# A change to a kernel

A Trainium2 kernel in raw Bass. Each change is traced through the code before it is run; then its result is given, and at the end why.

## The inputs

From the reference program:

~~~python
kernel_name = 'mk_vit_tower_cls_d1_tok_img4096_r4_7762e8'
~~~

The reference program's inputs, by name, type and shape:

~~~text
x: float32 [32, 128, 64, 2]
cls_tok: float32 [1, 1, 1024]
L0_tok_log_dt: float32 [128, 2]
L0_tok_Lambda: float32 [64, 2]
L0_attn_wq: float32 [1024, 1024]
L0_attn_wk: float32 [256, 1024]
L0_attn_wv: float32 [256, 1024]
L0_attn_wo: float32 [1024, 1024]
L0_ffn_bases: int8 [4, 1024, 1024]
L0_ffn_alphas: float32 [4, 1024, 1]
~~~

## The kernel

This version passes the check below. Parts that the changes do not touch are left out, as marked.

~~~python
import math
from contextlib import ExitStack
import numpy as np
import concourse.bass as bass
from concourse import mybir
F32 = mybir.dt.float32
F32R = mybir.dt.float32r
BF16 = mybir.dt.bfloat16
I8 = mybir.dt.int8
ALU = mybir.AluOpType
ACT = mybir.ActivationFunctionType
AX = mybir.AxisListType
P = 128
NB = 32
T = 128
D = 1024
NS = 64
IC = D // P
HD = 32
GROUPS = 4
KVW = 256
QKV = D + 2 * KVW
NA, NBT = 4, 256
NC, ND = 16, 16
EPS_TOK = 1e-7
EPS_LN = 1e-5
TWO_PI = 2.0 * math.pi
MAGIC = 1.5 * 2.0**23
TURN = 6.283185
NEG = -1.0e30
def host_constants():
    half = np.arange(P) // NS
    c = {}
    e = np.concatenate([ND * np.arange(NC), np.arange(ND), NBT * np.arange(NA)])
    c["exps"] = np.tile(e.astype(np.float32), (P, 1))
# ... lines 36 to 38 left out
    c["ident"] = np.eye(P, dtype=np.float32)
    q, k = np.arange(T)[:, None], np.arange(T)[None, :]
    c["mask"] = np.where(k <= q, 0.0, NEG).astype(np.float32)
    inv = 1.0 / 10000.0 ** (np.arange(0, HD, 2, dtype=np.float32) / HD)
    f = np.arange(T + 1, dtype=np.float32)[:, None] * inv[None, :].astype(np.float32)
    emb = np.concatenate([f, f], axis=-1)[1:]
    cos, sin = np.cos(emb).T, np.sin(emb).T
    sin = np.concatenate([-sin[: HD // 2], sin[HD // 2:]])
    c["rope"] = np.concatenate([np.tile(cos, (4, 1)), np.tile(sin, (4, 1))], axis=1).astype(np.float32)
    return c
def need(engine, semaphore, value):
    if not (isinstance(value, int) and value <= 0):
        engine.wait_ge(semaphore, value)
def hold(engine, passed):
    engine.sem_inc(passed, 1)
def position_tables(nc, mem, io):
    OB = D // P
    NK = 4
    NP = 3
    with ExitStack() as ctx:
        sb = lambda n, s, d=F32: ctx.enter_context(nc.sbuf_tensor(n, s, d))
        sem = lambda n: ctx.enter_context(nc.semaphore(n))
        H = P
# ... lines 62 to 81 left out
        F = sb("F", [P, 2, H])
        identf = sb("t_ident", [P, P])
        identb = sb("t_identb", [P, P], BF16)
        alpha = [sb(f"alpha{i}", [P, OB * NK]) for i in range(NP)]
        alpha_part = sb("alpha_part", [P, OB * NK, NP], BF16)
        base8 = [sb(f"base8_{i}", [P, NK, D], I8) for i in range(2)]
        base16 = [sb(f"base16_{i}", [P, NK, D], BF16) for i in range(2)]
# ... lines 89 to 92 left out
        pW = [ctx.enter_context(nc.psum_tensor(f"t_pW{i}", [P, IC // 2, P], F32)) for i in range(4)]
# ... lines 94 to 125 left out
        def _(sp):
            sp.dma_start(logdt[:], io["log_dt"].partition_broadcast(P)).then_inc(loaded, 16)
            for half in range(2):
                sp.dma_start(lam[NS * half:NS * half + NS, :], io["Lambda"]).then_inc(loaded, 16)
            sp.dma_start(exps[:], io["exps"]).then_inc(loaded, 16)
            sp.dma_start(shifts[:], io["shifts"]).then_inc(loaded, 16)
            sp.dma_start(alpha[0][:], io["alphas"]).then_inc(alpha_loaded, 16)
            sp.dma_start(identf[:], io["ident"]).then_inc(alpha_loaded, 16)
            def load_wo(n):
                need(sp, wo_low, n - 1)
                sp.dma_start(wo_in[n % 2][:], io["wo"][:, n, :]).then_inc(wo_loaded[n % 2], 16)
            for n in range(2):
                sp.dma_start(base8[n][:], io["bases"][:, n]).then_inc(base_loaded[n], 16)
            for n in range(2):
                load_wo(n)
            def store_parts(n):
                for q in range(2):
                    sp.wait_ge(wf_low, 2 * n + q + 1)
                    for k, name in enumerate(("wfh", "wfl")):
                        dst = io[name][:, 4 * q:4 * q + 4, n * P:(n + 1) * P]
                        sp.dma_start(dst, wf_parts[q][k][:].bitcast(F32)).then_inc(wf_stored[q], 16)
            for n in range(OB):
                if n + 2 >= OB:
                    half = slice(NS * (n % 2), NS * (n % 2) + NS)
                    other = slice(NS * (1 - n % 2), NS * (1 - n % 2) + NS)
                    sp.dma_start(mem["w1"][half], io["W"][half]).then_inc(mem["w_loaded"], 16)
                    sp.dma_start(mem["w2"][half], io["W"][other]).then_inc(mem["w_loaded"], 16)
                sp.wait_ge(wo_low, n + 1)
                for k, name in enumerate(("woh", "wol")):
                    sp.dma_start(io[name][:, n, :], wo_parts[n % 2][k][:].bitcast(F32)).then_inc(wo_stored[n % 2], 16)
                if n + 2 < OB:
                    load_wo(n + 2)
                store_parts(n)
            for i in range(2):
                sp.wait_ge(wo_stored[i], 16 * OB)
                sp.wait_ge(wf_stored[i], 32 * OB)
        @block.tensor
        def _(pe):
            def step(n, i, u):
                pe.wait_ge(cast, n + 1)
                pe.wait_ge(diag_ready, n + 1)
                for q in range(2):
                    need(pe, wf_low, 2 * n + q - 3)
                    for c in range(IC // 2):
                        col = (IC // 2 * q + c) * P
                        for k in range(NK):
                            for part in range(NP):
                                last = nc.tensor.matmul(pW[2 * u + q][:, c, :], base16[u][:, k, col:col + P],
                                                        diag[u][:, NP * k + part, :],
                                                        start=(k + part == 0), stop=(k == NK - 1 and part == NP - 1))
                    last.then_inc(wf_ready, 1)
            for u in range(2):
                step(u, 0, u)
            with pe.Fori(1, OB // 2) as i:
                for u in range(2):
                    step(2 * i + u, i, u)
        @block.gpsimd
        def _(pool):
            n = [0]
            def link(ins):
                n[0] += 1
                ins.then_inc(pool_chain, 1)
                pool.wait_ge(pool_chain, n[0])
            G_ = nc.gpsimd
# ... lines 190 to 195 left out
            def diagonal(b):
                need(pool, wf_ready, 2 * (b - 1))
                v = alpha_part[:, NK * b:NK * (b + 1), :].rearrange("p k r -> p (k r)")
                nc.gpsimd.tensor_tensor(diag[b % 2][:], identb[:].unsqueeze(1).broadcast_to([P, NK * NP, P]),
                                        v.unsqueeze(2).broadcast_to([P, NK * NP, P]), ALU.mult).then_inc(diag_ready, 1)
            def wo_lower(c):
                pool.wait_ge(wo_high, c + 1)
                G_.tensor_tensor(wo_parts[c % 2][1][:], wo_in[c % 2][:], wo_parts[c % 2][0][:].bitcast(F32),
                                 ALU.subtract).then_inc(wo_low, 1)
# ... lines 205 to 209 left out
            last.then_inc(mag_in, 1)
            for b in range(2, OB):
                wo_lower(b - 2)
                diagonal(b)
            for c in range(OB - 2, OB):
                wo_lower(c)
        @block.scalar
        def _(act):
            act.wait_ge(loaded, 80)
            nc.scalar.activation(dt[:], logdt[:], ACT.Exp).then_inc(dt_ready, 1)
            def cast_base(b):
                act.wait_ge(base_loaded[b % 2], 16 * (b // 2 + 1))
                need(act, wf_ready, 2 * (b - 1))
                nc.scalar.activation(base16[b % 2][:], base8[b % 2][:], ACT.Copy).then_inc(cast, 1)
            def load_base(b):
                act.wait_ge(cast, b - 1)
                act.dma_start(base8[b % 2][:], io["bases"][:, b]).then_inc(base_loaded[b % 2], 16)
            def wo_upper(c):
                act.wait_ge(wo_loaded[c % 2], 16 * (c // 2 + 1))
                if c >= 2:
                    act.wait_ge(wo_stored[c % 2], 32 * (c // 2))
                nc.scalar.activation(wo_parts[c % 2][0][:], wo_in[c % 2][:], ACT.Copy).then_inc(wo_high, 1)
            def wf_upper(b):
                for q in range(2):
                    act.wait_ge(wf_ready, 2 * b + q + 1)
                    if b >= 1:
                        act.wait_ge(wf_stored[q], 32 * b)
                    nc.scalar.activation(wf_parts[q][0][:], pW[2 * (b % 2) + q][:], ACT.Copy).then_inc(wf_high, 1)
# ... lines 238 to 243 left out
            nc.scalar.activation(em[:], z[:, :, 0, :], ACT.Tanh, scale=0.5).then_inc(tanh_ready, 1)
            for b in range(OB):
                wf_upper(b)
                if b + 2 < OB:
                    cast_base(b + 2)
                if b == 0:
                    act.wait_ge(mag_in, 1)
                    nc.scalar.activation(mag[:], mag[:], ACT.Exp).then_inc(mag_ready, 1)
                if b < 3:
                    lo, hi = spans[b]
                    act.wait_ge(phase_ready, b + 1)
                    nc.scalar.activation(trig[:, lo:hi], trig[:, lo:hi], ACT.Sin, scale=TURN).then_inc(sin_ready, 1)
                if b + 1 < OB:
                    wo_upper(b + 1)
                if b + 4 < OB:
                    load_base(b + 4)
        @block.vector
        def _(dve):
            n = [0]
            def link(ins):
                n[0] += 1
                ins.then_inc(chain, 1)
                dve.wait_ge(chain, n[0])
            V = nc.vector
            def wf_lower(*blocks):
                for b in blocks:
                    for q in range(2):
                        dve.wait_ge(wf_high, 2 * b + q + 1)
                        V.tensor_tensor(wf_parts[q][1][:], pW[2 * (b % 2) + q][:], wf_parts[q][0][:].bitcast(F32),
                                        ALU.subtract).then_inc(wf_low, 1)
# ... lines 274 to 284 left out
            link(V.tensor_scalar(turns[:], a[:, 1, :], 1.0 / TWO_PI, None, ALU.mult))
            V.tensor_scalar(z[:, 0], a[:], g[:, 3:4], None, ALU.mult).then_inc(a_ready, 1)
            dve.wait_ge(a_ready, 1)
            V.tensor_scalar(z[:, 1], z[:, 0], float(D), None, ALU.mult).then_inc(z_ready, 1)
            dve.wait_ge(z_ready, 1)
            yy = seg("Y").rearrange("p (s r h) -> p s r h", s=2, r=2)
            V.tensor_scalar(yy[:, 0], z[:, :, 1, :], 1.0 / TWO_PI, None, ALU.mult)
            link(V.tensor_scalar(yy[:, 1], z[:, :, 1, :], 0.5 / TWO_PI, None, ALU.mult))
            def phases(i, base, e0, ne, others):
                link(V.tensor_tensor(grid(seg(base), ne), *outer_of(turns[:], e0, ne), ALU.mult))
                for name, k in others:
                    link(V.tensor_scalar(seg(name), seg(base), shifts[:, k:k + 1], None, ALU.add))
                lo, hi = spans[i]
                x, k = trig[:, lo:hi], whole[:, 0:hi - lo]
                link(V.tensor_scalar(k, x, MAGIC, MAGIC, ALU.add, ALU.subtract))
                V.tensor_tensor(x, x, k, ALU.subtract).then_inc(phase_ready, 1)
                dve.wait_ge(phase_ready, i + 1)
# ... lines 302 to 354 left out
def token_kernels(nc, mem, io):
    HC = 4
    CH = P // HC
    PIECE = QKV * IC // CH
    NBUF = 2
    with ExitStack() as ctx:
        sb = lambda n, s, d=F32: ctx.enter_context(nc.sbuf_tensor(n, s, d))
        sem = lambda n: ctx.enter_context(nc.semaphore(n))
        w1, w2 = mem["w1"], mem["w2"]
        B = [sb(f"B{i}", [P, HC * NBT]) for i in range(NBUF)]
        B2 = [sb(f"B2_{i}", [P, HC * NBT]) for i in range(NBUF)]
        G = [sb(f"G{i}", [P, HC * NA * NB]) for i in range(NBUF)]
# ... lines 367 to 369 left out
        ps = [ctx.enter_context(nc.psum_tensor(f"kps{i}", [P, HC * NBT], F32)) for i in range(NBUF)]
        w_loaded = mem["w_loaded"]
# ... lines 372 to 384 left out
        def chunk(view, i, n):
            return view.rearrange("p (c q) -> p c q", c=CH)[:, bass.ds(i, 1), :].rearrange(
                "p o (h e) -> p (o h) e", e=n)
        def table(name, i, n):
            return chunk(trig[:, segs[name][0]:segs[name][0] + segs[name][1]], i, n)
        def b_product(C, D):
            return (C.unsqueeze(3).broadcast_to([P, HC, NC, ND]), D.unsqueeze(2).broadcast_to([P, HC, NC, ND]))
        def g_product(W, F):
            return (W.unsqueeze(2).broadcast_to([P, HC, NA, NB]), F.unsqueeze(3).broadcast_to([P, HC, NA, NB]))
# ... lines 394 to 396 left out
        def chunks(engine, step, tail=1):
            for u in range(NBUF):
                step(u, u, 0)
            with engine.Fori(1, CH // NBUF - tail) as j:
                for u in range(NBUF):
                    step(NBUF * j + u, u, j)
            for i in range(CH - NBUF * tail, CH):
                step(i, i % NBUF, i // NBUF)
        def load_piece(engine, i, u):
            src = io["wqkv"][:, bass.ds(i, 1), :].rearrange("p o q -> p (o q)")
            engine.dma_start(wst[u][:], src).then_inc(piece_loaded[u], 16)
        @block.sync
        def _(sp):
            for u in range(NBUF):
                load_piece(sp, u, u)
            def step(i, u, j):
                sp.wait_ge(evicted, i + 1)
                for a in range(NA):
                    dst = io["x_tok"][0:NB, bass.ds(i * HC, HC), NBT * a:NBT * (a + 1)]
                    src = xk[u][NB * a:NB * (a + 1), :].rearrange("c (h b) -> c h b", h=HC)
                    sp.dma_start(dst, src).then_inc(stored[u], 16)
            chunks(sp, step)
            for u in range(NBUF):
                sp.wait_ge(stored[u], 16 * NA * CH // NBUF)
        @block.gpsimd
        def _(pool):
            pool.wait_ge(w_loaded, 64)
            def step(i, u, j):
                need(pool, multiplied, i - 1)
                nc.gpsimd.tensor_tensor(b_view(B2[u][:]), *b_product(table("C2", i, NC), table("D2", i, ND)),
                                        ALU.mult).then_inc(b2, 1)
                nc.gpsimd.tensor_tensor(g_view(G2[u][:]), *g_product(chunk(w2[:], i, NB), chunk(mem["FA"][:, 1], i, NA)),
                                        ALU.mult).then_inc(g2, 1)
            chunks(pool, step)
        @block.vector
        def _(dve):
            dve.wait_ge(w_loaded, 64)
            def step(i, u, j):
                need(dve, multiplied, i - 1)
                nc.vector.tensor_tensor(b_view(B[u][:]), *b_product(table("C1", i, NC), table("D1", i, ND)),
                                        ALU.mult).then_inc(b1, 1)
                nc.vector.tensor_tensor(g_view(G[u][:]), *g_product(chunk(w1[:], i, NB), chunk(mem["FA"][:, 0], i, NA)),
                                        ALU.mult).then_inc(g1, 1)
                dve.wait_ge(hi_ready, i + 1)
                nc.vector.tensor_tensor(piece(mem["wl"], i), wst[u][:], piece(mem["wh"], i).bitcast(F32),
                                        ALU.subtract).then_inc(lo_ready, 1)
                dve.wait_ge(g1, i + 1)
                dve.wait_ge(g2, i + 1)
                nc.vector.tensor_tensor(G[u][:], G[u][:], G2[u][:], ALU.add).then_inc(g_ready, 1)
# ... lines 446 to 448 left out
            def step(i, u, j):
                pe.wait_ge(b1, i + 1)
                pe.wait_ge(b2, i + 1)
                pe.wait_ge(g_ready, i + 1)
                need(pe, evicted, i - 1)
                for h in range(HC):
                    cols = slice(h * NBT, (h + 1) * NBT)
                    for k, b in enumerate((B, B2)):
                        last = nc.tensor.matmul(ps[u][:, cols], G[u][:, h * P:(h + 1) * P], b[u][:, cols],
                                                start=(k == 0), stop=(k == 1))
                last.then_inc(multiplied, 1)
# ... lines 460 to 462 left out
            def upper(i, u, loads):
                act.wait_ge(piece_loaded[u], 16 * loads)
                nc.scalar.activation(piece(mem["wh"], i), wst[u][:], ACT.Copy).then_inc(hi_ready, 1)
            def load_next(i, u):
                act.wait_ge(lo_ready, i - 1)
                load_piece(act, i, u)
            upper(0, 0, 1)
            load_next(2, 0)
            def step(i, u, j):
                if not (isinstance(i, int) and i + 1 >= CH):
                    upper(i + 1, 1 - u, j + u + 1)
                act.wait_ge(multiplied, i + 1)
                need(act, stored[u], 16 * NA * j)
                nc.scalar.activation(xk[u][:], ps[u][:], ACT.Copy).then_inc(evicted, 1)
                if not (isinstance(i, int) and i + 3 >= CH):
                    load_next(i + 3, 1 - u)
            chunks(act, step, tail=2)
def attention(nc, mem, io):
    PAIRS = NB // 2
    W2 = 2 * T
    SCALE = 1.0 / math.sqrt(HD)
    ITEMS = [
# ... lines 485 to 489 left out
    FIRST = ([("x", -1, q) for q in range(4)] + [("cv",), ("ck",), ("cvt",)]
# ... lines 491 to 493 left out
    NFIRST = len(FIRST)
    assert NFIRST % 2 == 1
    PER_STEP = 20
    LAG = 4
    with ExitStack() as ctx:
        sb = lambda n, s, d=F32: ctx.enter_context(nc.sbuf_tensor(n, s, d))
        sem = lambda n: ctx.enter_context(nc.semaphore(n))
# ... lines 501 to 512 left out
        QT = [sb(f"a_QT{i}", [P, IC, W2]) for i in range(2)]
        KT = [sb(f"a_KT{i}", [P, 2, W2]) for i in range(2)]
        V = [sb(f"a_V{i}", [P, 2, KVW]) for i in range(2)]
# ... lines 516 to 528 left out
        pS = [ctx.enter_context(nc.psum_tensor(f"a_pS{j}", [P, 4 * T], F32)) for j in range(4)]
        pT = ctx.enter_context(nc.psum_tensor("a_pT", [P, 4 * T], F32))
        pO = ctx.enter_context(nc.psum_tensor("a_pO", [P, 4 * T], F32))
        pI = [ctx.enter_context(nc.psum_tensor(f"a_pI{j}", [P, 2 * W2], F32))[:, 0:W2] for j in range(2)]
# ... lines 533 to 547 left out
        roped = sem("a_roped")
        cls_ready = sem("a_cls_ready")
        scored = sem("a_scored")
        masked = sem("a_masked")
# ... lines 552 to 558 left out
        pt_ready = sem("a_pt_ready")
        pt_copied = sem("a_pt_copied")
# ... lines 561 to 565 left out
        def item_list(t, brings_next=True, brings_rows=True):
            out, n = [], 0
            base = NFIRST + PER_STEP * t
            for u, slot in enumerate(ITEMS):
                for k, item in enumerate(slot):
                    if (item[0] == "x" and brings_rows) or (item[0] != "x" and brings_next):
                        out.append((u, k, item, base + n, (NFIRST + n) % 2))
                        n += 1
            return out
        def slot_items(its, u, *positions):
            return [(item, g, half) for (v, k, item, g, half) in its if v == u and k in positions]
        def steps(engine, step):
            for t in range(2):
                step(t, t, True, True, True)
            with engine.Fori(1, PAIRS // 2 - 2) as i:
                for par in range(2):
                    step(2 * i + par, par, True, True, True)
            for t in range(PAIRS - 4, PAIRS):
                step(t, t % 2, t + 1 < PAIRS, t + 2 < PAIRS, t + 2 < PAIRS)
            step(PAIRS, 0, False, False, False)
        def norms_batch(t, u):
            return 2 * t + u // 2 + LAG + 1
        exists = lambda b: not isinstance(b, int) or b < NB
        is_unit = lambda s: not isinstance(s, int) or 0 <= s < 4 * PAIRS
        def earlier(t, u, n):
            return (t, u - n) if u >= n else (t - 1, u - n + 4)
        @block.sync
        def _(sp):
# ... lines 594 to 599 left out
            def load_x(b, par, waits=True):
                if isinstance(b, int) and b == 1:
                    sp.wait_ge(cls_stored, 16)
                sp.wait_ge(xn_ready, b)
                src = io["x_tok"][bass.ds(b, 1)].rearrange("o t d -> (o t) d")
                sp.dma_start(xt[par][:], src).then_inc(x_loaded[par], 16)
# ... lines 606 to 610 left out
            def load_parts():
                sp.wait_ge(item_ready, NFIRST + PER_STEP * (PAIRS - 2) + PER_STEP - 8)
                for name in ("woh", "wol", "wfh"):
                    dst = mem[name].rearrange("p (i n) -> p i n", i=IC).bitcast(F32)
                    sp.dma_start(dst, io[name]).then_inc(mem["parts_loaded"], 16)
            def step(t, par, nxt, rows, norm):
                if isinstance(t, int) and t == PAIRS - 1:
                    load_parts()
                for u in range(4):
                    s = 4 * t + u
                    if is_unit(s - 3):
                        store(s - 3, *earlier(t, u, 3))
                    if u % 2 == 1 and norm:
                        b = norms_batch(t, u) + 1
                        if exists(b):
                            load_x(b, (u // 2 + LAG + 2) % 2)
            def store(s, t, u):
                sp.wait_ge(o_ready, s + 3)
                b = 2 * t + u // 2
                dst = io["attn"][bass.ds(b, 1), :, 512 * (u % 2):512 * (u % 2) + 512].rearrange("o p n -> (o p) n")
                sp.dma_start(dst, ob[u % 2][:]).then_inc(o_stored[u % 2], 16)
# ... lines 632 to 635 left out
        def _(pool):
# ... lines 637 to 639 left out
            def root(n):
                pool.wait_ge(var_eps, n + 1)
                nc.gpsimd.tensor_tensor(rstd[:], mv[:, 1:2], minus_half[:], ALU.pow).then_inc(rstd_ready, 1)
            def rotate(item, g, pair, r, par, buf):
                if item[0] == "q":
                    pool.wait_ge(item_taken, g + 1)
                else:
                    pool.wait_ge(key_ready, 2 * pair + item[1] + 1)
                out = QT[par][:, item[1], :] if item[0] == "q" else KT[par][:, item[1], :]
                both = lambda ap: ap.rearrange("p (b t) -> p b t", b=2)
                sin = rope[:, 1:2, :].broadcast_to([P, 2, T])
                nc.gpsimd.tensor_tensor(both(rs[buf][:]), both(rs[buf][:]), sin, ALU.mult).then_inc(sin_done, 1)
                pool.wait_ge(sin_done, r + 1)
                nc.gpsimd.tensor_tensor(out, rc[buf][:], rs[buf][:], ALU.add).then_inc(roped, 1)
            def normalize(s, par):
                pool.wait_ge(rec_ready, s + 1)
                hold(pool, passed_pool)
                for j in range(4):
                    for m in range(4):
                        i = 4 * j + m
                        v = pr[par][:, i * T:(i + 1) * T]
                        last = nc.gpsimd.tensor_scalar(v, v, rec[par][:, i:i + 1], 1.0, ALU.mult, ALU.mult)
                    last.then_inc(normed, 1)
# ... lines 663 to 669 left out
            for n in range(4, LAG + 2):
                root(n)
            def step(t, par, nxt, rows, norm):
                its = item_list(t, nxt, rows)
                r = 0
                for u in range(4):
                    for k in range(0, 5, 2):
                        if k == 4 and is_unit(4 * t + u - 1):
                            normalize(4 * t + u - 1, (u + 1) % 2)
                        for item, g, half in slot_items(its, u, k):
                            if item[0] in "qk":
                                rotate(item, g, t + 1, 10 * (t + 1) + r, 1 - par, r % 2)
# ... lines 682 to 686 left out
        def _(act):
            def high(item, g, half, par):
                act.wait_ge(item_ready, g + 1)
                b, q = max(item[1], 0) % 2, item[2]
                nc.scalar.activation(xh[par][:, 2 * q:2 * q + 2, b * T:(b + 1) * T],
                                     pI[half].rearrange("p (i t) -> p i t", i=2), ACT.Copy).then_inc(high_ready, 1)
            def exponentials(s, j, par):
                act.wait_ge(bias_ready, 4 * s + j + 1)
                for m in range(4):
                    i = 4 * j + m
                    v = pr[par][:, i * T:(i + 1) * T]
                    last = nc.scalar.activation(v, v, ACT.Exp, bias=nm[par][:, i:i + 1], scale=SCALE,
                                                accum_out=sums[par][:, i:i + 1])
                last.then_inc(exped, 1)
            def copy_pt(s, j):
                act.wait_ge(pt_ready, 4 * s + j + 1)
                need(act, pv_done, 4 * s + j - 1)
                nc.scalar.activation(pt[j % 2][:], pT[:], ACT.Copy).then_inc(pt_copied, 1)
            for g, item in enumerate(FIRST):
                if item[0] == "x":
                    high(item, g, g % 2, 1 if item[1] < 0 or item[1] > 1 else 0)
            def step(t, par, nxt, rows, norm):
                its = item_list(t, nxt, rows)
                for u in range(4):
                    s = 4 * t + u
                    soft = lambda *js: [exponentials(s - 1, j, (u + 1) % 2) for j in js if is_unit(s - 1)]
                    copies = lambda *js: [copy_pt(s - 2, j) for j in js if is_unit(s - 2)]
                    soft(0, 1)
                    copies(0)
                    for item, g, half in slot_items(its, u, 1):
                        high(item, g, half, par)
                    soft(2, 3)
                    if is_unit(s - 1):
                        nc.scalar.activation(ecls[(u + 1) % 2][:], nm[(u + 1) % 2][:], ACT.Exp).then_inc(ecls_ready, 1)
                    copies(1)
                    for item, g, half in slot_items(its, u, 3):
                        high(item, g, half, par)
                    copies(2, 3)
            steps(act, step)
        @block.vector
        def _(dve):
            V_ = nc.vector
            both = lambda ap: ap.rearrange("p (b t) -> p b t", b=2)
            def statistics(n, par, loads):
                dve.wait_ge(x_loaded[par], 16 * loads)
                for h in range(2):
                    last = V_.bn_stats(stats[:, h, :], xt[par][:, 512 * h:512 * h + 512])
                last.then_inc(stats_ready, 1)
                dve.wait_ge(stats_ready, n + 1)
                need(dve, xn_ready, n)
                hold(dve, passed_vector)
                V_.bn_aggr(mv[:], stats[:]).then_inc(mv_ready, 1)
                dve.wait_ge(mv_ready, n + 1)
                V_.tensor_scalar(mv[:, 1:2], mv[:, 1:2], EPS_LN, None, ALU.add).then_inc(var_eps, 1)
            def normalized(n, par, g_last):
                need(dve, item_ready, g_last + 1)
                dve.wait_ge(rstd_ready, n + 1)
                V_.tensor_scalar(xn[:], xt[par][:], mv[:, 0:1], rstd[:], ALU.subtract, ALU.mult).then_inc(xn_ready, 1)
            def take_rows(item, half, par, n):
                b, q = max(item[1], 0) % 2, item[2]
                dve.wait_ge(high_ready, n + 1)
                hi = xh[par][:, 2 * q:2 * q + 2, b * T:(b + 1) * T].bitcast(F32)
                V_.tensor_tensor(xl[par][:, 2 * q:2 * q + 2, b * T:(b + 1) * T],
                                 pI[half].rearrange("p (i t) -> p i t", i=2), hi,
                                 ALU.subtract).then_inc(item_taken, 1)
            def take(item, g, half, pair, r, par, buf):
                src = pI[half]
                dve.wait_ge(item_ready, g + 1)
                if item[0] == "v":
                    V_.tensor_tensor(V[par][:, item[1], :], src, vrow[:], ALU.subtract).then_inc(item_taken, 1)
                    return
                need(dve, roped, r - 1)
                cos = rope[:, 0:1, :].broadcast_to([P, 2, T])
                V_.tensor_tensor(both(rc[buf][:]), both(src), cos, ALU.mult)
                V_.stream_shuffle(rs[buf][:], src, [(i + HD // 2) % HD for i in range(HD)]).then_inc(item_taken, 1)
                if item[0] == "k":
                    dve.wait_ge(item_taken, g + 1)
                    V_.tensor_scalar(rc[buf][:], rc[buf][:], kcls[:, item[1]:item[1] + 1], None,
                                     ALU.subtract).then_inc(key_ready, 1)
            def mask_scores(s, j, par):
                dve.wait_ge(scored, 4 * s + j + 1)
                if j == 3:
                    need(dve, pt_ready, 4 * (s - 1))
                heads = lambda ap: ap.rearrange("p (m k) -> p m k", m=4)
                v = heads(pr[par][:, 4 * T * j:4 * T * (j + 1)])
                V_.tensor_tensor(v, heads(pS[j][:]), mask[:].unsqueeze(1).broadcast_to([P, 4, T]),
                                 ALU.add).then_inc(masked, 1)
                dve.wait_ge(masked, 4 * s + j + 1)
                V_.tensor_reduce(mx[par][:, 4 * j:4 * j + 4], v, AX.X, ALU.max).then_inc(maxed, 1)
                dve.wait_ge(maxed, 4 * s + j + 1)
                V_.tensor_scalar(nm[par][:, 4 * j:4 * j + 4], mx[par][:, 4 * j:4 * j + 4], -SCALE, 0.0,
                                 ALU.mult, ALU.min).then_inc(bias_ready, 1)
            def reciprocals(s, par):
                dve.wait_ge(exped, 4 * s + 4)
                dve.wait_ge(ecls_ready, s + 1)
                V_.tensor_tensor(sums[par][:], sums[par][:], ecls[par][:], ALU.add).then_inc(summed, 1)
                dve.wait_ge(summed, s + 1)
                V_.reciprocal(rec[par][:], sums[par][:]).then_inc(rec_ready, 1)
            dve.wait_ge(const_loaded, 48)
            rows_par = lambda item: 1 if item[1] < 0 or item[1] > 1 else 0
            last_of = {item[1]: g for g, item in enumerate(FIRST) if item[0] == "x"}
            statistics(0, 1, 1)
# ... lines 789 to 791 left out
            for g, item in enumerate(FIRST):
                if item[0] == "x":
                    take_rows(item, g % 2, rows_par(item), n)
                    n += 1
                    if item[2] == 3:
                        tile = item[1] + 2
                        normalized(tile, (tile - 1) % 2, g)
                        if tile < LAG + 1:
                            statistics(tile + 1, tile % 2, (tile + 1) // 2 + (1 if tile % 2 == 0 else 1))
                    continue
                dve.wait_ge(item_ready, g + 1)
# ... lines 803 to 807 left out
                elif item[0] == "cvt":
                    V_.tensor_copy(vcol[:], src).then_inc(item_taken, 1)
                    dve.wait_ge(item_taken, g + 1)
                    for kb in range(2):
                        V_.tensor_copy(ob[kb][:], vcol[:, kb:kb + 1].broadcast_to([P, 4 * T])).then_inc(o_ready, 1)
                else:
                    take(item, g, g % 2, 0, r, 0, r % 2)
                    r += item[0] != "v"
            def step(t, par, nxt, rows, norm):
                its = item_list(t, nxt, rows)
                r = [0]
                def takes(u, k):
                    for item, g, half in slot_items(its, u, k):
                        if item[0] == "x":
                            take_rows(item, half, par, 20 + 8 * t + 4 * item[1] + item[2])
                        else:
                            take(item, g, half, t + 1, 10 * (t + 1) + r[0], 1 - par, r[0] % 2)
                            r[0] += item[0] != "v"
                for u in range(4):
                    s = 4 * t + u
                    q = (u + 1) % 2
                    soft = lambda *js: [mask_scores(s - 1, j, q) for j in js if is_unit(s - 1)]
                    soft(0, 1)
                    takes(u, 0)
                    if is_unit(s - 3):
                        take_output(s - 3, *earlier(t, u, 3))
                    soft(2)
                    takes(u, 1)
                    soft(3)
                    takes(u, 2)
                    if is_unit(s - 1):
                        reciprocals(s - 1, q)
                    takes(u, 3)
                    takes(u, 4)
                    b = norms_batch(t, u)
                    if norm and exists(b):
                        bpar = (u // 2 + LAG + 1) % 2
                        if u % 2 == 0:
                            statistics(b + 1, bpar, loads(b, u, t))
                        else:
                            g_last = [g for item, g, _ in slot_items(its, u, 3) if item[0] == "x"]
                            normalized(b + 1, bpar, g_last[0])
            def loads(b, u, t):
                return t + (LAG + 1 + u // 2) // 2 + 1 + (1 if (u // 2 + LAG + 1) % 2 == 1 else 0)
            def take_output(s, t, u):
                dve.wait_ge(pv_done, 4 * s + 4)
                dve.wait_ge(o_stored[u % 2], 16 * (2 * t + u // 2 + 1))
                V_.tensor_scalar(ob[u % 2][:], pO[:], vcol[:, u % 2:u % 2 + 1], None, ALU.add).then_inc(o_ready, 1)
            steps(dve, step)
        @block.tensor
        def _(pe):
            pe.wait_ge(const_loaded, 48)
            def three(out, lhs, rhs):
                n = 3 * IC
                for i in range(IC):
                    for k, (a, b) in enumerate(((0, 0), (0, 1), (1, 0))):
                        last = nc.tensor.matmul(out, lhs(a, i), rhs(b, i), start=(i == 0 and k == 0),
                                                stop=(i == IC - 1 and k == 2))
                return last
            def product(item, g, half, par, all_taken=False):
                need(pe, item_taken, g if all_taken else g - 1)
                out = pI[half]
                X = (xh[par], xl[par])
                W = (wh, wl)
# ... lines 872 to 874 left out
                        last = nc.tensor.transpose(out[:, i * T:(i + 1) * T],
                                                   xn[:, (2 * q + i) * P:(2 * q + i + 1) * P], ident[:])
                elif item[0] == "q":
                    last = three(out, lambda k, i: W[k][:, i, item[1] * P:(item[1] + 1) * P],
                                 lambda k, i: X[k][:, i, :])
                elif item[0] == "k":
                    c = D + item[1] * P
                    last = three(out, lambda k, i: W[k][:, i, c:c + P], lambda k, i: X[k][:, i, :])
                elif item[0] in ("v", "cv"):
                    b = item[1] if item[0] == "v" else 0
                    last = three(out, lambda k, i: X[k][:, i, b * T:(b + 1) * T],
                                 lambda k, i: W[k][:, i, D + KVW:D + 2 * KVW])
                else:
                    for kb in range(2):
                        c = D + kb * P + (KVW if item[0] == "cvt" else 0)
                        last = three(out[:, 2 * kb:2 * kb + 2], lambda k, i: W[k][:, i, c:c + P],
                                     lambda k, i: X[k][:, i, 0:2])
                last.then_inc(item_ready, 1)
            def scores(s, u, par):
                b, kb = u // 2, u % 2
                for m in range(4):
                    for j in range(4):
                        rows = slice(HD * j, HD * (j + 1))
                        if m == 0:
                            need(pe, masked, 4 * s + j - 3)
                        last = nc.tensor.matmul(pS[j][:, m * T:(m + 1) * T],
                                                QT[par][rows, 4 * kb + m, b * T:(b + 1) * T],
                                                KT[par][rows, kb, b * T:(b + 1) * T], start=True, stop=True)
                        if m == 3:
                            last.then_inc(scored, 1)
            def transposed(s, j, par):
                pe.wait_ge(normed, 4 * s + j + 1)
                need(pe, pt_copied, 4 * s + j)
                for m in range(4):
                    i = 4 * j + m
                    last = nc.tensor.transpose(pT[:, m * T:(m + 1) * T], pr[par][:, i * T:(i + 1) * T], ident[:])
                last.then_inc(pt_ready, 1)
            def weighted(s, j, u, par):
                b, kb = u // 2, u % 2
                pe.wait_ge(pt_copied, 4 * s + j + 1)
                if j == 0:
                    need(pe, o_ready, s + 2)
                c = HD * (4 * kb + j)
                nc.tensor.matmul(pO[HD * j:HD * (j + 1), :], V[par][:, b, c:c + HD], pt[j % 2][:],
                                 start=True, stop=True).then_inc(pv_done, 1)
            seen = False
            for g, item in enumerate(FIRST):
                if item[0] == "x":
                    pe.wait_ge(xn_ready, item[1] + 2)
                    product(item, g, g % 2, 1 if item[1] < 0 or item[1] > 1 else 0)
                else:
                    fresh = FIRST[g - 1][0] == "x"
                    product(item, g, g % 2, 1 if item[0][0] == "c" else 0, all_taken=fresh)
            def step(t, par, nxt, rows, norm):
                its = item_list(t, nxt, rows)
                def products(u, k):
                    for item, g, half in slot_items(its, u, k):
                        if item[0] == "x":
                            pe.wait_ge(xn_ready, 2 * t + LAG + item[1] + 2)
                            product(item, g, half, par)
                        else:
                            product(item, g, half, 1 - par, all_taken=isinstance(g, int) and g == NFIRST)
                for u in range(4):
                    s = 4 * t + u
                    w = earlier(t, u, 2)
                    tr = lambda j: transposed(s - 2, j, u % 2) if is_unit(s - 2) else None
                    wt = lambda j: weighted(s - 2, j, w[1], par if u >= 2 else 1 - par) if is_unit(s - 2) else None
                    products(u, 0)
                    if is_unit(s - 3):
                        weighted(s - 3, 3, earlier(t, u, 3)[1], par if u >= 3 else 1 - par)
                    tr(0)
                    products(u, 1)
                    products(u, 2)
                    wt(0)
                    tr(1)
                    products(u, 3)
                    products(u, 4)
                    wt(1)
                    tr(2)
                    if is_unit(s):
                        if u < 2:
                            pe.wait_ge(roped, 10 * t + (5 if u == 0 else 10))
                        scores(s, u, par)
                    wt(2)
                    tr(3)
            steps(pe, step)
def feed_forward(nc, mem, io):
    TILES = NB + 1
    HALF = D // 2
    with ExitStack() as ctx:
        sb = lambda n, s, d=F32: ctx.enter_context(nc.sbuf_tensor(n, s, d))
        sem = lambda n: ctx.enter_context(nc.semaphore(n))
        mem["wfl"] = sb("g_wfl", [P, IC * D], F32R)[:]
        ident = sb("g_ident", [P, P])
        at = [sb(f"g_at{i}", [P, D]) for i in range(2)]
        x = [sb(f"g_x{i}", [P, D]) for i in range(2)]
        ah = sb("g_ah", [P, IC, T], F32R)
        al = sb("g_al", [P, IC, T], F32R)
        h2 = [sb(f"g_h{i}", [P, D]) for i in range(3)]
        xn = sb("g_xn", [P, D])
        xh = sb("g_xh", [P, IC, T], F32R)
# ... lines 976 to 980 left out
        pP = ctx.enter_context(nc.psum_tensor("g_pP", [P, D], F32))
        pX = ctx.enter_context(nc.psum_tensor("g_pX", [P, D], F32))
        pF = ctx.enter_context(nc.psum_tensor("g_pF", [P, D], F32))
# ... lines 984 to 1006 left out
        U = 6
        def tiles(engine, step):
            for u in range(U):
                step(u, u, 0)
            with engine.Fori(1, TILES // U) as i:
                for u in range(U):
                    step(U * i + u, u, i)
            done = TILES // U * U
            for b in range(done, TILES):
                step(b, b % U, b // U)
        def loads_of(u, i):
            return U // 2 * i + u // 2 + 1
        @block.sync
        def _(sp):
            sp.dma_start(ident[:], io["ident"]).then_inc(const_loaded, 16)
            def load(b, u):
                need(sp, al_ready, b - 1)
                src = io["attn"][bass.ds(b, 1)].rearrange("o p n -> (o p) n")
                sp.dma_start(at[u % 2][:], src).then_inc(at_loaded[u % 2], 16)
                need(sp, h_ready, 2 * (b - 1))
                src = io["x_tok"][bass.ds(b, 1)].rearrange("o t d -> (o t) d")
                sp.dma_start(x[u % 2][:], src).then_inc(x_loaded[u % 2], 16)
# ... lines 1029 to 1031 left out
            def step(b, u, i):
                if not (isinstance(b, int) and b + 2 >= TILES):
                    load(b + 2, u)
                sp.wait_ge(y_ready, 2 * (b + 1))
                if isinstance(b, int) and b == NB:
                    sp.dma_start(io["out"][:, 0, :], h2[u % 3][0:NB, :]).then_inc(stored[u % 3], 16)
                else:
                    dst = io["out"][bass.ds(b, 1), 1:T + 1, :].rearrange("o t d -> (o t) d")
                    sp.dma_start(dst, h2[u % 3][:]).then_inc(stored[u % 3], 16)
# ... lines 1041 to 1044 left out
        def _(pool):
            nc.gpsimd.memset(minus_half[:], -0.5).then_inc(half_ready, 1)
            pool.wait_ge(half_ready, 1)
            def step(b, u, i):
                pool.wait_ge(var_eps, b + 1)
                nc.gpsimd.tensor_tensor(rstd[:], mv[:, 1:2], minus_half[:], ALU.pow).then_inc(rstd_ready, 1)
            tiles(pool, step)
        @block.scalar
        def _(act):
            def high_attn(b, u, loads):
                act.wait_ge(at_loaded[u % 2], 16 * loads)
                need(act, projected, 2 * b)
                nc.scalar.activation(ah[:].rearrange("p i t -> p (i t)"), at[u % 2][:], ACT.Copy).then_inc(ah_ready, 1)
            high_attn(0, 0, 1)
            high_attn(1, 1, 1)
            def step(b, u, i):
                for h in range(2):
                    act.wait_ge(transposed, 2 * b + h + 1)
                    need(act, fed, 2 * b)
                    nc.scalar.activation(xh[:, 4 * h:4 * h + 4, :], pX[:, HALF * h:HALF * (h + 1)].rearrange(
                        "p (i t) -> p i t", i=4), ACT.Copy).then_inc(xh_ready, 1)
                if not (isinstance(b, int) and b + 2 >= TILES):
                    high_attn(b + 2, u, loads_of(u + 2, i))
            tiles(act, step)
        @block.vector
        def _(dve):
            V_ = nc.vector
            def low_attn(b, u):
                dve.wait_ge(ah_ready, b + 1)
                V_.tensor_tensor(al[:].rearrange("p i t -> p (i t)"), at[u % 2][:],
                                 ah[:].rearrange("p i t -> p (i t)").bitcast(F32), ALU.subtract).then_inc(al_ready, 1)
            def residual_and_norm(b, u, i):
# ... lines 1077 to 1091 left out
                dve.wait_ge(mv_ready, b + 1)
                V_.tensor_scalar(mv[:, 1:2], mv[:, 1:2], EPS_LN, None, ALU.add).then_inc(var_eps, 1)
                dve.wait_ge(rstd_ready, b + 1)
                need(dve, transposed, 2 * b)
# ... lines 1096 to 1118 left out
            def three(out, parts, weights, h, done):
                cols = slice(HALF * h, HALF * (h + 1))
                for i in range(IC):
                    for k, (a, b) in enumerate(((0, 0), (0, 1), (1, 0))):
                        last = nc.tensor.matmul(out[:, cols], parts[a][:, i, :], weights[b][:, i, cols],
                                                start=(i == 0 and k == 0), stop=(i == IC - 1 and k == 2))
                last.then_inc(done, 1)
            def project(b):
                pe.wait_ge(al_ready, b + 1)
                need(pe, h_ready, 2 * b)
                for h in range(2):
                    three(pP, (ah, al), (woh, wol), h, projected)
# ... lines 1131 to 1147 left out
def build(nc, io):
    with ExitStack() as ctx:
        keep = lambda c, n, s, d=F32: c.enter_context(nc.sbuf_tensor(n, s, d))[:]
        io["x_tok"] = nc.dram_tensor("x_tok", [NB + 1, T, D], F32, kind="Internal").ap()
        io["attn"] = nc.dram_tensor("attn", [NB + 1, P, D], F32, kind="Internal").ap()
        for name in ("woh", "wol", "wfh", "wfl"):
            io[name] = nc.dram_tensor(name, [P, IC, D], F32, kind="Internal").ap()
        mem = {}
        mem["parts_loaded"] = ctx.enter_context(nc.semaphore("parts_loaded"))
        with ExitStack() as tabs:
# ... lines 1158 to 1163 left out
            mem["w_loaded"] = tabs.enter_context(nc.semaphore("w_loaded"))
# ... lines 1165 to 1169 left out
            W = IC * QKV
            region = ctx.enter_context(nc.sbuf_tensor("weights", [P, 2 * W], F32R, side="right"))
# ... lines 1172 to 1177 left out
def kernel(x, cls_tok, L0_tok_log_dt, L0_tok_Lambda, L0_attn_wq, L0_attn_wk, L0_attn_wv, L0_attn_wo,
# ... lines 1179 to 1198 left out
    io = {}
    for name, a in arrays.items():
        io[name] = nc.dram_tensor("in_" + name, a.shape, mybir.dt.from_np(a.dtype), kind="ExternalInput").ap()
    io["out"] = nc.dram_tensor("out_tokens", (NB, T + 1, D), F32, kind="ExternalOutput").ap()
# ... lines 1203 to 1206 left out
~~~

## The check

Each version is built for the chip and then run in the instruction-level simulator with its race detector on. The run must end, and the outputs must be finite and agree with the reference within bounds. A version can fail by a data race, a semaphore race, a deadlock, NaN or inf, wrong values, a read of memory that it has not written, or a refusal by the build. The simulator fills memory that was never written with NaN and refuses most reads of bytes that still belong to an earlier tile. The race detector takes semaphore waits and drains, with what follows from them, as order. Queue order serves between TensorE's matmuls and transposes, except in the row-tile case below; on another engine it does not order a compute instruction's write after an earlier compute instruction's read, whatever the distance. It also counts as data races, when nothing orders them, two engines on one PSUM bank and 32-partition quadrant, reads included; two matmuls from different row tiles of one tiling mode into one bank and quadrant; and two Pool instructions in which different Q7 cores both read or both write the same 16 partitions, the cores being counted from each operand's start partition. A wait on an engine's compute instruction covers its earlier compute instructions. Most reads of SBUF or PSUM bytes last written under another tensor's name are refused, padding included.

## Change 1, to the kernel above

~~~diff
--- before.py
+++ after.py
@@ -145,17 +145,17 @@
                         dst = io[name][:, 4 * q:4 * q + 4, n * P:(n + 1) * P]
                         sp.dma_start(dst, wf_parts[q][k][:].bitcast(F32)).then_inc(wf_stored[q], 16)
             for n in range(OB):
-                if n + 2 >= OB:
-                    half = slice(NS * (n % 2), NS * (n % 2) + NS)
-                    other = slice(NS * (1 - n % 2), NS * (1 - n % 2) + NS)
-                    sp.dma_start(mem["w1"][half], io["W"][half]).then_inc(mem["w_loaded"], 16)
-                    sp.dma_start(mem["w2"][half], io["W"][other]).then_inc(mem["w_loaded"], 16)
                 sp.wait_ge(wo_low, n + 1)
                 for k, name in enumerate(("woh", "wol")):
                     sp.dma_start(io[name][:, n, :], wo_parts[n % 2][k][:].bitcast(F32)).then_inc(wo_stored[n % 2], 16)
                 if n + 2 < OB:
                     load_wo(n + 2)
                 store_parts(n)
+                if n < 2:
+                    half = slice(NS * n, NS * n + NS)
+                    other = slice(NS * (1 - n), NS * (1 - n) + NS)
+                    sp.dma_start(mem["w1"][half], io["W"][half]).then_inc(mem["w_loaded"], 16)
+                    sp.dma_start(mem["w2"][half], io["W"][other]).then_inc(mem["w_loaded"], 16)
             for i in range(2):
                 sp.wait_ge(wo_stored[i], 16 * OB)
                 sp.wait_ge(wf_stored[i], 32 * OB)
@@ -890,7 +890,9 @@
                         last = three(out[:, 2 * kb:2 * kb + 2], lambda k, i: W[k][:, i, c:c + P],
                                      lambda k, i: X[k][:, i, 0:2])
                 last.then_inc(item_ready, 1)
-            def scores(s, u, par):
+            def scores(s, t, u, par):
+                if u < 2:
+                    pe.wait_ge(roped, 10 * t + (5 if u == 0 else 10))
                 b, kb = u // 2, u % 2
                 for m in range(4):
                     for j in range(4):
@@ -917,7 +919,6 @@
                 c = HD * (4 * kb + j)
                 nc.tensor.matmul(pO[HD * j:HD * (j + 1), :], V[par][:, b, c:c + HD], pt[j % 2][:],
                                  start=True, stop=True).then_inc(pv_done, 1)
-            seen = False
             for g, item in enumerate(FIRST):
                 if item[0] == "x":
                     pe.wait_ge(xn_ready, item[1] + 2)
@@ -939,22 +940,23 @@
                     w = earlier(t, u, 2)
                     tr = lambda j: transposed(s - 2, j, u % 2) if is_unit(s - 2) else None
                     wt = lambda j: weighted(s - 2, j, w[1], par if u >= 2 else 1 - par) if is_unit(s - 2) else None
+                    sc = lambda u: scores(s, t, u, par) if is_unit(s) else None
                     products(u, 0)
                     if is_unit(s - 3):
                         weighted(s - 3, 3, earlier(t, u, 3)[1], par if u >= 3 else 1 - par)
                     tr(0)
                     products(u, 1)
                     products(u, 2)
+                    if not nxt:
+                        sc(u)
                     wt(0)
                     tr(1)
                     products(u, 3)
                     products(u, 4)
                     wt(1)
                     tr(2)
-                    if is_unit(s):
-                        if u < 2:
-                            pe.wait_ge(roped, 10 * t + (5 if u == 0 else 10))
-                        scores(s, u, par)
+                    if nxt:
+                        sc(u)
                     wt(2)
                     tr(3)
             steps(pe, step)
~~~

### Trace

1. The diff, hunk by hunk.
- Hunk 1, `position_tables`, sync queue: four DMAs from `io["W"]` into `mem["w1"]` and `mem["w2"]` move from before the stores of n = 6, 7 to after `store_parts(n)` of n = 0, 1. Semaphore `w_loaded`.
- Hunk 2, `scores`: gains parameter `t`, and the `roped` wait moves inside it.
- Hunk 3: `seen = False` is removed.
- Hunk 4, PE `step`: new lambda `sc`. With `nxt` true the place is unchanged. With `nxt` false, scores are issued after `products(u, 2)`, ahead of `wt(0)`, `tr(1)`, `wt(1)` and `tr(2)`. It touches `pS`, `scored`, and indirectly `pr`.

2. Hunk 1, halves. Old n = 6 gives n % 2 = 0: `half` 0:64, `other` 64:128. Old n = 7 gives 64:128 and 0:64. New n = 0 and n = 1 give the same slices. The increments are 4 × 16 = 64, which meets `pool.wait_ge(w_loaded, 64)` and `dve.wait_ge(w_loaded, 64)`. Source and destination are unchanged.

3. Could the earlier DMA land on bytes still in use? The destinations are named in `mem`. Their allocation in `build` is left out, as are parts of `position_tables`. In the printed lines of `position_tables` nothing else reads or writes `w1` or `w2`. The old DMAs were also issued inside this phase with no dedicated wait on a table buffer. Nothing printed conflicts.

4. Does hunk 1 block the queue? The new DMAs carry no wait. The `load_wo` and `store_parts` order is otherwise the same, and wf stores still follow `wf_low`. No cycle arises.

5. Hunk 2. The only printed call becomes `scores(s, t, u, par)`, with matching arity. For t = 15 the waits are `roped` 155 at u = 0 and 160 at u = 1. Pool makes those rotations in its step 14, index 10 * 15 + r, so a full step before. For symbolic t the wait sits directly before the same matmuls as before. `sc = lambda u: ...` captures `s` and `t` of the current iteration and is called within it. Hunk 3 removes a name that no printed line reads.

6. Where does `nxt` become false? `steps` passes `t + 1 < PAIRS`, so t = 12, 13, 14 keep true, t = 15 is false, and t = 16 is false with `is_unit(s)` false for s = 64 and up. The moved scores are therefore units 60, 61, 62, 63. At t = 15 `item_list` is empty, so every `products` call is empty.

7. Does the early position deadlock? At unit 60, `scores` waits `masked` up to 4 * 60 + 3 - 3 = 240, which is `mask_scores(59, 3)`. DVE runs it in slot 60 after `take_output(57)`, which waits `pv_done` 4 * 57 + 4 = 232. PE issued `weighted(57, 3)` at the start of slot 60. `mask_scores(59, 3)` also waits `pt_ready` 4 * 58 = 232, all transposes of unit 57, issued by the end of slot 59. None of this needs PE's `wt(0)` or `tr(1)` of slot 60. No cycle.

8. Are the `pS` banks safe? Each bank j is rewritten only after `masked` 4s + j - 3, DVE's read of the previous unit. `pT`, `pO` and `pI` are separate tensors, and `scores` does not write them.

9. The next question is `pr`. DVE writes it through `v = heads(pr[par][:, 4 * T * j:4 * T * (j + 1)])` in `mask_scores`. Unit 60 uses `pr[0]`, and so does unit 58, which PE reads with `nc.tensor.transpose(pT..., pr[par][:, i * T:(i + 1) * T], ident[:])`. So `mask_scores(60, j)` must come after `transposed(58, j)`. Its waits are `scored` 4 * 60 + j + 1, plus, only for j == 3, `pt_ready` 4 * 59 = 236.

10. In a middle trip, say unit 20 with `nxt` true, PE issues tr(0), tr(1), tr(2) of unit 18 and then `scores(20)`. A wait on PE's `scored` covers the earlier PE instructions, so j = 0, 1, 2 are covered by `scored` and j = 3 by the explicit wait. That explains why only j == 3 has its own wait.

11. At unit 60 PE's order is now `weighted(57, 3)`, `transposed(58, 0)`, `scores(60)`, `weighted(58, 0)`, `transposed(58, 1)`, `weighted(58, 1)`, `transposed(58, 2)`. `scored` ≥ 242 for j = 1 covers `transposed(58, 0)` but not `transposed(58, 1)`.

12. Does another chain order it? DVE before `mask_scores(60, 1)` has passed, in slot 60, `reciprocals(59)`, which waits `exped` 240 and `ecls_ready` 60. ACT in slot 60 issues `soft(0, 1)`, `copies(0)`, `soft(2, 3)`, the `ecls` activation, and only then `copies(1)`. So `ecls_ready` brings `copy_pt(58, 0)`, hence `pt_ready` 233 (tr(0)), and nothing about tr(1) at 234. `take_output(57)` brings `pv_done` 232 only. With `nxt`, `norm` and `rows` false, no `rstd_ready`, `roped` or `item_ready` wait stands between. In slot 61, `soft(0, 1)` comes first, ahead of `take_output(58)`.

13. For j = 2 the question closes differently. `take_output(58)` waits `pv_done` 236, completed by `weighted(58, 3)`, which PE issues after all transposes of unit 58, and it precedes `soft(2)` on DVE. j = 0 is covered by tr(0) being ahead of scores, and j = 3 by `pt_ready`. Only j = 1 is open.

14. Does the other direction help? `transposed(58, 1)` waits `normed` 234 and `pt_copied` 233. Neither depends on DVE's unit-60 mask, so the transpose is not forced after the write either. DVE's write to `pr[0][:, 512:1024]` and PE's read of those columns are unordered. The same pair arises at units 61 (with 59), 62 and 63. On an actual schedule PE may well reach the transpose first, so values could survive. The missing order remains whatever the timing.

15. Ranking. Hunks 1 to 3 show no fault in the printed lines. The moved scores remove the cover that `scored` gave to `transposed(s - 2, 1)`, and no wait replaces it, on every schedule. The forecast is a data race on `pr` between DVE `mask_scores(60, 1)` and PE `transposed(58, 1)`.

Verdict before the run: it fails with a data race (chance of passing: 4 in 100).

### Result

The version failed with a data race.

~~~text
RaceCondition: Single-core race (core 0)
WRITE(a_pr0) without proper synchronization with prior op READ(a_pr0) which is PE instruction #8158, but this WRITE is only synchronized with PE instructions through #8154.
Prior Instruction I-10747 :  PE Matmult wait:S[a_pt_copied]>=233 out=[dt.float32@a_pT_set:[[512, 128], [1, 128]]] in=[dt.float32@a_ident_set:[[128, 128], [1, 128]], dt.float32@a_pr0_set+512:[[2048, 128], [1, 128]]] start_tensor_calc=True stop_tensor_calc=True is_transpose=True tile_size=(128, 128) tile_position=(0, 0) 
Current Instruction I-6070 : DVE TensorTensor wait:S[a_scored]>=242 out=[dt.float32@a_pr0_set+512:[[2048, 128], [1, 512]]] in=[dt.float32@a_pS1_set:[[512, 128], [1, 512]], dt.float32@a_mask_set:[[128, 128], [0, 4], [1, 128]]] op=AluOpType.add  update:S[a_masked]++1
~~~

## Trying a fix

Steps 11 to 13 found it: offset 512 of `a_pr0` is j = 1, `a_scored` >= 242 is unit 60's wait, and `a_pt_copied` >= 233 marks `transposed(58, 1)`. `mask_scores(s, 1)` must wait for `pt_ready` 4 * (s - 1) - 2, keeping the early scores.

~~~diff
--- before.py
+++ after.py
@@ -766,6 +766,6 @@
             def mask_scores(s, j, par):
                 dve.wait_ge(scored, 4 * s + j + 1)
-                if j == 3:
-                    need(dve, pt_ready, 4 * (s - 1))
+                if j % 2 == 1:
+                    need(dve, pt_ready, 4 * (s - 1) + j - 3)
                 heads = lambda ap: ap.rearrange("p (m k) -> p m k", m=4)
                 v = heads(pr[par][:, 4 * T * j:4 * T * (j + 1)])
~~~

For unit 60, j = 1 now waits for `pt_ready` 234, the increment of `transposed(58, 1)`; j = 3 keeps 236. That transpose needs `masked` only up to unit 59, through `scores(60)`, and `pt_copied` 233, so no cycle arises. Units 0 and 1 skip the wait. `take_output(s - 2)` covers j = 2. The remaining risks are one more computed wait in the loop and a second fault in left-out lines, both small. Chance of passing: 90 in 100.

The patched version passed the check.

The passed run confirms that the `pt_ready` wait for j = 1 removes the reported race and leaves no other that the check reports; the patched version was not run on a chip. The patch cures the fault and keeps the early scores. Where scores follow `tr(2)`, `scored` already gives that order. Placing the early `sc(u)` after `tr(1)` would also mend it, but would give up part of the move. The moved W loads were not tested alone.

## Why change 1 failed

The deciding rule comes from the check's text: a wait on an engine's compute instruction covers its earlier compute instructions, and nothing queued after it. Before the change `tr(0)`, `tr(1)` and `tr(2)` preceded `scores` in every slot, so the `scored` waits covered these reads without naming them.

The Trainium skill's architecture page calls unsynced concurrent access to the same memory a real hazard, so a chip could transpose unit 60's masked scores in place of unit 58's normalized values; not run.

The trace in hindsight. Steps 11, 12 and 13 decided it, and they hold: the cover ends at the first transpose, no other chain reaches the second, and j = 2 and j = 3 are protected by `pv_done` and `pt_ready`. Step 3 rested partly on left-out lines of `build` and `position_tables`; the patched version keeps the moved W loads and passed, which settles that doubt for the simulator only. The same pair at units 61, 62 and 63 follows from the code but is not in the message; the patched wait covers those units too.

To carry over. When instructions that signal a semaphore are moved earlier on an engine's queue, list the accesses that waits on that semaphore had covered by position, and check for each buffer slice that a later conflicting access on another engine is still ordered after them, by its own wait or through another chain.
